# A change to a kernel

A Trainium2 kernel in raw Bass. Each change is traced through the code before it is run; then its result is given, and at the end why.

## The inputs

From the reference program:

~~~python
kernel_name = 'mk_adj_preln_d2_adj_128_8f1b4a'
~~~

The reference program's inputs, by name, type and shape:

~~~text
x: float32 [16, 1024, 128]
adj: float32 [1024, 1024]
L0_gnn_weight: float32 [128, 128]
L0_gnn_bias: float32 [128]
L1_gnn_w3_w: float32 [128, 256]
L1_gnn_w3_b: float32 [128]
L1_gnn_u3_w: float32 [128, 128]
L1_gnn_u3_b: float32 [128]
L1_gnn_w4_w: float32 [128, 256]
L1_gnn_w4_b: float32 [128]
L1_gnn_w5_w: float32 [128, 256]
L1_gnn_w5_b: float32 [128]
L1_gnn_u5_w: float32 [128, 128]
L1_gnn_u5_b: float32 [128]
~~~

## The kernel

This version passes the check below. Parts that the changes do not touch are left out, as marked.

~~~python
import concourse.bass as bass
from concourse import mybir
from contextlib import ExitStack
def gnn_kernel(nc, x, adj, w0, b0, w3, b3, u3, c3, w4, b4, w5, b5, u5, c5, out):
    F32 = mybir.dt.float32
    F16 = mybir.dt.float16
    I32 = mybir.dt.int32
    ACT = mybir.ActivationFunctionType
    ALU = mybir.AluOpType
    BATCHES, NODES, D = x.shape
    P = 128
    BLOCKS = NODES // P
    HALF = NODES // 2
    HB = BLOCKS // 2
# ... lines 15 to 18 left out
    EPS = 1e-5
    K_A0, K_S1, K_S2, K_A1, K_S3, K_B1, K_S4 = range(7)
# ... lines 21 to 27 stand in the diff
    SIDES = (slice(0, 4, 3), slice(1, 3))
    SCALE16 = 1024.0
# ... lines 30 to 41 left out
    with ctx:
# ... lines 43 to 50 left out
        t_hi = sb("t_hi", [P, KS, HB, HALF], F16)
        t_lo = sb("t_lo", [P, KS, HB, HALF], F16)
# ... lines 53 to 58 left out
        ones = sb("ones", [P, P])
        block_max = sb("block_max", [P, BLOCKS])
        tops = sb("tops", [P, 2])
        top_diag = sb("top_diag", [P, 2, P])
        top = sb("top", [P, 2])
# ... lines 64 to 84 left out
        t2_rows = s16[:, :, :, :].rearrange("p s q n -> p (s q n)").bitcast(F32).rearrange(
            "p (b q k) -> p b q k", b=HB, k=HB)
        nx_hi = sb("nx_hi", [P, 8, HB, D], F16)
        nx_lo = sb("nx_lo", [P, 8, HB, D], F16)
        ny_hi = sb("ny_hi", [P, 8, HB, D], F16)
# ... lines 90 to 98 stand in the diff
        m_hi = sb("m_hi", [P, 4, HALF], F16)
        m_lo = sb("m_lo", [P, 4, HALF], F16)
        rh = sb("rh", [P, 4, HALF])
        m_sum = rh
# ... lines 103 to 108 stand in the diff
        rstd = two("rstd", [P, 2 * BLOCKS])
        var_eps = two("var_eps", [P, 2 * BLOCKS])
        newton = two("newton", [P, 2 * BLOCKS])
        shift = two("shift", [P, 2 * BLOCKS])
        ps_a, ps_b, ps_c = bank("ps_a"), bank("ps_b"), bank("ps_c")
# ... lines 114 to 117 left out
        L_BANK = {0: ps_v[0], 3: ps_v[1], 2: ps_u[0], 1: ps_u[1]}
        END_BANK = {0: ps_u[0], 3: ps_u[1], 2: ps_u[2], 1: ps_a}
# ... lines 120 to 125 stand in the diff
        b0_in = sem("b0_in")
        adj_in_done = [sem(f"adj_in_done{k}") for k in range(BLOCKS)]
# ... lines 128 to 130 left out
        top_ready = sem("top_ready")
# ... lines 132 to 135 left out
        wT_done = sem("wT_done")
        w_hi_done = sem("w_hi_done")
        w_lo_done = sem("w_lo_done")
        bias_done = sem("bias_done")
        adjT_done = sem("adjT_done")
        t_sum_done = sem("t_sum_done")
        t_hi_done = sem("t_hi_done")
        t_lo_done = sem("t_lo_done")
# ... lines 144 to 151 left out
        prod_done = sem("prod_done")
# ... lines 153 to 155 left out
        l0_done = sem("l0_done")
        end_done = sem("end_done")
        evac_done = sem("evac_done")
        m_hi_done = sem("m_hi_done")
# ... lines 160 to 166 left out
        n_hi_done = [sem(f"n_hi_done{layer}") for layer in range(2)]
        c_done = sem("c_done")
        m_lo_done = sem("m_lo_done")
# ... lines 170 to 177 left out
        x1_ready = sem("x1_ready")
# ... lines 179 to 181 left out
        n_sum_done = [sem(f"n_sum_done{layer}") for layer in range(2)]
        n_lo_done = [sem(f"n_lo_done{layer}") for layer in range(2)]
# ... lines 184 to 187 left out
        def quarter(t, q):
            return t[:, HB * q:HB * (q + 1), :]
        def flat(t):
            return t.rearrange("p b d -> p (b d)")
        def rows(t, b0_, k0):
# ... lines 193 to 200 stand in the diff
            layer(0, 0)
            layer(0, 1)
# ... lines 203 to 227 left out
            return ROUNDS * p + 2 + 2 * t + slot + (slot + 1 if t == END and not final(p) else 0)
        def g_layer(p, slot):
# ... lines 230 to 235 stand in the diff
        def sums_made(s):
            p, t, slot = step_of(s)
# ... lines 238 to 240 left out
        def moments(e, p, layer, slot):
# ... lines 242 to 244 left out
            def wait_apart(done):
                e.wait_ge(op, c + done)
                e.sem_inc(moment_asked, 1)
# ... lines 248 to 271 left out
                e.tensor_tensor(r[:, :], r[:, :], t[:, :], op=ALU.mult).then_inc(op, 1)
            e.wait_ge(op, c + MOMENT_OPS - 1)
# ... lines 274 to 282 stand in the diff
                if p > 1:
# ... lines 284 to 293 stand in the diff
        block = ctx.enter_context(nc.Block())
        @block.sync
        def _(sp):
            def batches(p, slot):
                return slice(4 * p + 2 * slot, 4 * p + 2 * slot + 2)
# ... lines 299 to 305 stand in the diff
                             x_dram[:, batches(p, slot), :]).then_inc(x_loaded[n % 4], 16)
            def store(p, slot):
                n = n_layer(p, slot)
                sp.wait_ge(out_ready, 2 * n + 2)
                sp.dma_start(out_dram[:, batches(p, slot), :],
                             xr[n % 4].rearrange("p (n b) d -> p n (b d)", n=2)
                             ).then_inc(stored[n % 4], 16)
            def turn(p, t, slot, g):
                s, e = n_step(p, t, slot), n_sum(p, t, slot)
                if t == 0 and slot == 0:
                    for k in range(2):
                        sp.wait_ge(first_in[1][k], 4 * 16 * (p + 1))
# ... lines 318 to 395 left out
        def _(pool):
# ... lines 397 to 401 left out
            def scale_weights():
# ... lines 403 to 422 left out
                for w, by, also in ((WZR, GATES, m_inv[:, :]), (WR, GATES, m_inv[:, :]), (WV, CAND, m_inv[:, :]),
                                    (UZR, GATES, 1.0 / SCALE16), (UV, CAND, 1.0 / SCALE16)):
                    last = nc.gpsimd.tensor_scalar(w_raw[:, w, :], w_raw[:, w, :], w_scale[:, by:by + 1], also,
# ... lines 426 to 437 left out
        def _(pe):
            pe.wait_ge(ident_done, 2)
            def transpose_rows(k, js=range(HB)):
                for j in js:
                    unit = HB * T_RANK[k] + j
# ... lines 443 to 449 stand in the diff
                    for i in range(HB):
                        last = nc.tensor.transpose(ps_adj[unit % len(ps_adj)][:, i * P:(i + 1) * P],
                                                   T_ROWS[k][:, j, :, i], ident[:, :])
# ... lines 453 to 458 stand in the diff
                last.then_inc(wT_done, 1)
            def block_product(k, a_hi, a_lo, js=range(HB)):
                opens, o = k in OPENS, P_BANK[k]
                for j in js:
                    for n, (a, b) in enumerate(((a_hi, t_hi), (a_hi, t_lo), (a_lo, t_hi))):
                        last = nc.tensor.matmul(o[:, :], a[:, PLACE[k], j, :], b[:, k, j, :],
                                                start=(opens and j == 0 and n == 0), stop=(j == HB - 1 and n == 2),
                                                skip_group_check=not opens)
# ... lines 467 to 473 stand in the diff
                elif k == K_S2:
                    pe.wait_ge(evac_done, 3 * g + 1)
                elif k == K_S3:
                    pe.wait_ge(evac_done, 3 * g + 2)
                elif k == K_B1:
# ... lines 479 to 484 stand in the diff
                n = n_layer(p, slot)
                if js[0] == 0:
                    bank_free(g_layer(p, slot), k)
                    pe.wait_ge(n_hi_done[0], split_count(n, k))
                    pe.wait_ge(n_lo_done[0], split_count(n, k))
                block_product(k, ny_hi, ny_lo, js)
            def rest_of_layer(p, slot):
                layer_product(p, slot, K_S1)
                layer_product(p, slot, K_S2)
                layer_product(p, slot, K_A1, range(HB // 2))
                layer_product(p, slot, K_S3)
                layer_product(p, slot, K_A1, range(HB // 2, HB))
                layer_product(p, slot, K_B1)
# ... lines 498 to 503 stand in the diff
                    pe.wait_ge(n_lo_done[1], split_count(n, k))
# ... lines 505 to 518 left out
            def r_product(g, q):
                pe.wait_ge(m_hi_done, 4 * g + POS[q] + 1)
                pe.wait_ge(m_lo_done, 4 * g + POS[q] + 1)
                product(U_BANK[q], WR, m_hi, m_lo, q, start=False).then_inc(r_done, 1)
            def z_product(s, q):
                pe.wait_ge(r_ready, 4 * s + POS[q] + 1)
                product(U_BANK[q], WZR, m_hi, m_lo, q, start=False, reopen=True).then_inc(z_done, 1)
            def v_product(s, q):
                if 4 * s + POS[q] >= 2:
                    pe.wait_ge(cand_ready, 4 * s + POS[q] - 1)
                product(V_BANK[q], WV, m_hi, m_lo, q, stop=False)
                pe.wait_ge(rh_hi_done, 4 * s + POS[q] + 1)
                pe.wait_ge(rh_lo_done, 4 * s + POS[q] + 1)
# ... lines 532 to 539 stand in the diff
                    nc.tensor.matmul(out_block, m_hi[:, q, c], w_hi[:, L0, :], start=True, stop=False)
# ... lines 541 to 584 stand in the diff
                    v_product(s, 2)
                    v_product(s, 1)
                    rest_of_layer(p, slot)
            def step(p, t, slot):
                g, s, before = g_step(p, t, slot), n_step(p, t, slot), layer_before(p, t, slot)
                step_product(p, t, slot, K_A0)
# ... lines 591 to 593 left out
                else:
                    if s > 0:
                        pe.wait_ge(cand_ready, 4 * s)
                        pe.wait_ge(z_ready, 4 * s)
                    for q in QUARTERS:
                        layer_out(*before, q)
                step_product(p, t, slot, K_S1)
                step_product(p, t, slot, K_S2)
                step_product(p, t, slot, K_A1)
                step_product(p, t, slot, K_S3)
# ... lines 604 to 608 left out
                if before is not None:
                    pe.wait_ge(x1_ready, 4 * n_layer(*before) + 4)
# ... lines 611 to 634 left out
            for q in QUARTERS:
                pe.wait_ge(h_ready, 2 * s + 1 + POS[q] // 2)
                for k in range(HB):
                    last = nc.tensor.transpose(END_BANK[q][:, k * P:(k + 1) * P], h[1][:, q, k * P:(k + 1) * P],
                                               ident[:, :])
                last.then_inc(end_done, 1)
        @block.scalar
        def _(act):
            act.dma_start(w_raw[:, L0, :], w0).then_inc(w0_in, 16)
            nc.scalar.preload_act_table(ACT.Sigmoid)
            act.wait_ge(adj_in_done[HB - 1], 16)
            for n, w in enumerate((w3, w4, w5)):
                act.dma_start(w_in[:, 2 * n:2 * n + 2, :], w.rearrange("o (a c) -> o a c", a=2)
                              ).then_inc(weights_in, 16)
            for k, w in ((UZR, u3), (UV, u5)):
                act.dma_start(w_raw[:, k, :], w).then_inc(weights_in, 16)
# ... lines 651 to 661 stand in the diff
                act.wait_ge(w0_in, 16)
                nc.scalar.activation(w_hi[:, L0, :], w_raw[:, L0, :], ACT.Identity, scale=top_scale[:, 1:2]
                                     ).then_inc(w_hi_done, 1)
            def round_turned_weights():
                act.wait_ge(wT_done, 1)
                nc.scalar.activation(w_hi[:, 1:5, :].rearrange("p k d -> p (k d)"), ps_u[0][:, :], ACT.Copy)
                nc.scalar.activation(w_hi[:, 5, :], ps_u[1][:, 0:D], ACT.Copy).then_inc(w_hi_done, 1)
            def ysc_free(p, layer, slot):
                if layer == 0 and slot == 0 and p > 0:
                    act.wait_ge(n_lo_done[1], 4 * n_layer(p - 1, 1) + 4)
                elif layer == 0 and slot == 1:
                    act.wait_ge(n_lo_done[0], 4 * n_layer(p, 0) + 4)
# ... lines 674 to 677 left out
            def normalise(p, layer, slot, quarters=range(4)):
                n = n_layer(p, slot)
                act.wait_ge(moment_op[layer], MOMENT_OPS * (n + 1))
                if quarters[0] == 0:
                    ysc_free(p, layer, slot)
                source = xr[n % 4]
                for q in quarters:
                    for b in range(HB * q, HB * (q + 1)):
                        last = nc.scalar.activation(ysc[:, b, :], source[:, b, :], ACT.Relu,
                                                    bias=shift[slot][:, b:b + 1], scale=rstd[slot][:, b:b + 1])
                    last.then_inc(y_ready[layer], 1)
            def round_n(p, layer, slot, part):
                n, dest = n_layer(p, slot), (ny_hi, nx_hi)[layer]
                rows4 = ysc[:, :, :].rearrange("p (q b) d -> p q (b d)", q=4)
                dest8 = dest[:, :, :, :].rearrange("p k b d -> p k (b d)")
                if part < 2:
                    act.wait_ge(y_ready[layer], 4 * n + 2 * part + 2)
                else:
                    act.wait_ge(n_sum_done[layer], 4 * n + part + 1)
# ... lines 697 to 703 stand in the diff
                                     ).then_inc(h16_hi_done, 1)
            def round_s(p, t, slot, part):
                e = n_sum(p, t, slot)
                act.wait_ge(s_done, 4 * e + 2 * part + 2)
                for k in ((K_S1, K_S2), (K_S3, K_S4))[part]:
                    if e > 0:
                        act.wait_ge(turned_hi[k], 16 * e)
                nc.scalar.activation(s16_hi[:, 2 * part:2 * part + 2, :], state_sum[:, 2 * part:2 * part + 2, :],
                                     ACT.Copy).then_inc(s16_hi_done, 1)
            def evacuate(g, s, n, order=STEP_ORDER):
                k, q = ((K_A0, 0), (K_S2, 1), (K_S3, 3))[n]
# ... lines 715 to 725 stand in the diff
                    act.wait_ge(c_done, 3 * g + {0: 1, 3: 2, 1: 3}[q])
                    source = m_sum[:, q, :]
                nc.scalar.activation(m_hi[:, q, :], source, ACT.Copy, scale=M_SCALE).then_inc(m_hi_done, 1)
            def candidate(s, q):
                act.wait_ge(v_done, 4 * s + POS[q] + 1)
                nc.scalar.activation(cand[:, q, :], V_BANK[q][:, :], ACT.Tanh,
                                     bias=bias[:, BV:BV + 1], scale=w_inv[:, CAND:CAND + 1]).then_inc(cand_ready, 1)
            def sigmoid_r(s, q):
                act.wait_ge(r_done, 4 * s + POS[q] + 1)
# ... lines 735 to 743 left out
            def round_rh(s, q):
                act.wait_ge(rh_done, 4 * s + POS[q] + 1)
                nc.scalar.activation(rh_hi[:, q, :], rh[:, q, :], ACT.Copy).then_inc(rh_hi_done, 1)
            def layer(p, slot):
                g = g_layer(p, slot)
                if p == 0 and slot == 0:
                    normalise(0, 0, 0)
# ... lines 751 to 791 stand in the diff
                    s = n_step(p - 1, t, other)
# ... lines 793 to 795 left out
                    evacuate(g, s + 1, 0, LAYER_ORDER)
# ... lines 797 to 816 left out
            def step(p, t, slot):
# ... lines 818 to 902 left out
                if steps_ahead(p, t, slot, 3, 1):
                    round_n(p + 1, 0, 0, 3)
                if steps_ahead(p, t, slot, END, 1):
                    round_n(p + 1, 1, 0, 3)
# ... lines 907 to 912 stand in the diff
                candidate(s, q)
        @block.vector
        def _(dve):
            def block_top(b):
                dve.wait_ge(adj_in_done[b], 16)
                last = nc.vector.tensor_reduce(block_max[:, b:b + 1], adj_in[:, b, :], axis=mybir.AxisListType.X,
                                               op=ALU.max, apply_absolute_value=True)
                if b == BLOCKS - 1:
                    last.then_inc(top_op, 1)
            def top_factors():
# ... lines 923 to 929 left out
                dve.wait_ge(ident_done, 2)
# ... lines 931 to 939 stand in the diff
                                        ALU.mult, ALU.max).then_inc(top_op, 1)
# ... lines 941 to 947 left out
                nc.vector.tensor_scalar(l0_inv[:, :], top_inv[:, 0:1], 2.0 ** -M_EXP, top_inv[:, 1:2],
                                        ALU.mult, ALU.mult).then_inc(top_ready, 1)
            def sum_rows(k):
                if k == K_S1:
                    dve.wait_ge(adjT_done, HB)
                    nc.vector.tensor_sub(A11, A21, A11).then_inc(t_sum_done, 1)
                elif k == K_S2:
# ... lines 955 to 970 stand in the diff
                        ).then_inc(t_lo_done, 1)
            def sum_weights():
                dve.wait_ge(weights_in, 5 * 16)
                nc.vector.tensor_add(w_raw[:, WZR:WV + 1, :], w_in[:, 0:6:2, :], w_in[:, 1:6:2, :]
                                     ).then_inc(w_sum, 1)
                dve.wait_ge(w_sum, 1)
                nc.vector.tensor_sub(w_raw[:, WZR, :], w_raw[:, WZR, :], w_raw[:, WR, :]).then_inc(w_sum, 1)
                dve.wait_ge(w_sum, 2)
                nc.vector.tensor_reduce(w_max[:, :], w_raw[:, WZR:UV + 1, :], axis=mybir.AxisListType.X, op=ALU.max,
                                        apply_absolute_value=True).then_inc(w_maxed, 1)
# ... lines 981 to 985 left out
            def rest_weights():
                dve.wait_ge(w_hi_done, 1)
                nc.vector.scalar_tensor_tensor(out=w_lo[:, L0, :], in0=w_raw[:, L0, :], scalar=top_scale[:, 1:2],
                                               in1=w_hi[:, L0, :], op0=ALU.mult, op1=ALU.subtract
                                               ).then_inc(w_lo_done, 1)
# ... lines 991 to 995 left out
            def statistics0(p, slot):
                n = n_layer(p, slot)
                source = xr[n % 4]
                dve.wait_ge(x_loaded[n % 4], 16 * (n // 4 + 1))
                for b in range(2 * BLOCKS):
                    last = nc.vector.bn_stats(stats[slot][:, b, :], source[:, b, :])
                last.then_inc(stats_done[0], 1)
            def bias_x(p, slot):
                n = n_layer(p, slot)
                dve.wait_ge(b0_in, 16)
                dve.wait_ge(y_ready[0], 4 * n + 4)
                nc.vector.tensor_add(xr[n % 4], xr[n % 4], b0_rows[:, :].unsqueeze(1).to_broadcast([P, 2 * BLOCKS, D])
                                     ).then_inc(x_biased, 1)
            def layer_sum(p, slot):
                n = n_layer(p, slot)
                x1 = xr[n % 4]
                dve.wait_ge(x_biased, n + 1)
                def quarter_stats(q):
                    dve.wait_ge(x1_ready, 4 * n + POS[q] + 1)
                    for b in range(HB * q, HB * (q + 1)):
                        last = nc.vector.bn_stats(stats[slot][:, b, :], x1[:, b, :])
                    if POS[q] == 3:
                        last.then_inc(stats_done[1], 1)
                for k, q in enumerate(QUARTERS):
                    dve.wait_ge(l0_done, 4 * n + POS[q] + 1)
                    nc.vector.scalar_tensor_tensor(out=flat(quarter(x1, q)), in0=L_BANK[q][:, :], scalar=l0_inv[:, :],
                                                   in1=flat(quarter(x1, q)), op0=ALU.mult, op1=ALU.add
                                                   ).then_inc(x1_ready, 1)
                    if k > 0:
                        quarter_stats(QUARTERS[k - 1])
                quarter_stats(QUARTERS[3])
            def rest_n(p, layer, slot, part):
                n, hi, lo = n_layer(p, slot), (ny_hi, nx_hi)[layer], (ny_lo, nx_lo)[layer]
# ... lines 1029 to 1040 stand in the diff
                if 0 in parts:
                    dve.wait_ge(n_lo_done[layer], 4 * n + 2)
                    if layer == 0:
                        dve.wait_ge(y_ready[0], 4 * n + 4)
                    nc.vector.tensor_add(b1, b0_, b1).then_inc(done, 1)
                    nc.vector.tensor_sub(b0_, a0, b0_).then_inc(done, 1)
                if 1 in parts:
                    dve.wait_ge(done, 4 * n + 1)
                    nc.vector.tensor_sub(a0, b1, a0).then_inc(done, 1)
                    dve.wait_ge(done, 4 * n + 3)
                    nc.vector.tensor_sub(a1, a1, a0).then_inc(done, 1)
            def first_h(p, slot):
                for k in range(2):
                    part = (slice(None), slice(2 * k, 2 * k + 2), slice(None))
                    dve.wait_ge(first_in[slot][k], 4 * 16 * (p + 1))
                    nc.vector.tensor_add(h[slot][part], h16_hi[slot][part], h16_lo[slot][part]
                                         ).then_inc(h_first_done, 1)
            def sum_m(g, q, order=STEP_ORDER):
                k, bank_in, evac = {0: (K_A1, ps_b, 1), 3: (K_S3, ps_c, 3), 1: (K_S4, ps_c, 2)}[q]
                dve.wait_ge(evac_done, 3 * g + evac)
# ... lines 1061 to 1068 stand in the diff
                part = (slice(None), SIDES[side], slice(None))
                dve.wait_ge(cand_ready, 4 * s + 2 * side + 2)
                nc.vector.scalar_tensor_tensor(out=cand[part], in0=cand[part], scalar=SCALE16, in1=h[slot][part],
# ... lines 1072 to 1074 left out
                nc.vector.tensor_mul(cand[part], cand[part], z[part]).then_inc(zdiff_done, 1)
                dve.wait_ge(zdiff_done, 2 * s + side + 1)
                nc.vector.tensor_add(h[slot][part], h[slot][part], cand[part]).then_inc(h_ready, 1)
            def rest_h16(s, slot, side):
                part = (slice(None), SIDES[side], slice(None))
# ... lines 1080 to 1108 left out
            def output(p, slot, high, batch):
                n = n_layer(p, slot)
                x1 = xr[n % 4][:, BLOCKS * batch:BLOCKS * (batch + 1), :].rearrange("p b d -> p (b d)")
                part = (n16_hi if high else n16_lo)[slot][:, 2 * batch:2 * batch + 2, :, :].rearrange("p q b d -> p (q b d)")
                dve.wait_ge((end_hi_in if high else end_lo_in)[batch], 2 * 16 * (n + 1))
                if high:
                    dve.wait_ge(out_lo_ready, 2 * n + batch + 1)
                nc.vector.scalar_tensor_tensor(out=x1, in0=part, scalar=1.0 / SCALE16, in1=x1, op0=ALU.mult,
                                               op1=ALU.add).then_inc(out_ready if high else out_lo_ready, 1)
            def layer(p, slot):
                g = g_layer(p, slot)
                if p == 0 and slot == 0:
                    statistics0(0, 0)
                    for b in range(BLOCKS):
                        block_top(b)
# ... lines 1124 to 1172 stand in the diff
                    s, e = n_step(p - 1, t, other), n_sum(p - 1, t, other)
                    if slot == 1:
                        rest_n(p, 0, 1, 2)
# ... lines 1176 to 1198 left out
            def step(p, t, slot):
# ... lines 1200 to 1293 left out
                if p > 0 and t == 1 and slot == 0:
                    for high in (False, True):
                        for batch in range(2):
                            output(p - 1, 1, high, batch)
                if first0 and p == 0:
# ... lines 1299 to 1304 stand in the diff
            new_state(s, 1, 1)
            for q in QUARTERS:
                dve.wait_ge(end_done, POS[q] + 1)
# ... lines 1308 to 1328 left out
~~~

## The check

Each version is built for the chip and then run in the instruction-level simulator with its race detector on. The run must end, and the outputs must be finite and agree with the reference within bounds. A version can fail by a data race, a semaphore race, a deadlock, NaN or inf, wrong values, a read of memory that it has not written, or a refusal by the build. The simulator fills memory that was never written with NaN and refuses most reads of bytes that still belong to an earlier tile.

## Change 1, to the kernel above

~~~diff
--- before.py
+++ after.py
@@ -21,7 +21,9 @@
     KS = 7
     STEP_ORDER = (K_A0, K_S1, K_S2, K_A1, K_S3, K_B1, K_S4)
     LAYER_ORDER = (K_A0, K_S1, K_S2, K_S3, K_A1, K_B1, K_S4)
-    START_ORDER = (K_A0, K_A1, K_S1, K_S2, K_S3, K_B1, K_S4)
+    K_Y12 = KS
+    DIRECT = ((0, K_A0, K_A1), (2, K_A0, K_A1), (3, K_Y12, K_S4), (1, K_Y12, K_S4))
+    DIRECT_RANK = {0: 0, 2: 1, 3: 2, 1: 3}
     PLACE = {K_A0: 0, K_A1: 1, K_B1: 3, K_S2: 4, K_S4: 5, K_S3: 6, K_S1: 7}
     QUARTERS = (0, 3, 2, 1)
     POS = {0: 0, 3: 1, 2: 2, 1: 3}
@@ -90,9 +92,6 @@
         ny_lo = sb("ny_lo", [P, 8, HB, D], F16)
         n16_hi = [ny_hi[:, 4 * k:4 * k + 4, :, :] for k in range(2)]
         n16_lo = [ny_lo[:, 4 * k:4 * k + 4, :, :] for k in range(2)]
-        w_room = nx_hi[:, :, :, :].rearrange("p k b d -> p (k b d)").bitcast(F32)
-        w_raw = w_room[:, 0:6 * D].rearrange("p (k d) -> p k d", d=D)
-        w_in = w_room[:, 6 * D:12 * D].rearrange("p (k d) -> p k d", d=D)
         xr = [sb(f"xr{k}", [P, 2 * BLOCKS, D])[:, :, :] for k in range(3)]
         xr.append(area[:, 3, :, :].rearrange("p q n -> p (q n)").rearrange("p (b d) -> p b d", d=D))
         ysc = sb("ysc", [P, 2 * BLOCKS, D])
@@ -103,6 +102,8 @@
         cand = rh
         rh_hi = sb("rh_hi", [P, 4, HALF], F16)
         rh_lo = sb("rh_lo", [P, 4, HALF], F16)
+        w_raw, w_in = (half[:, :, :].rearrange("p q n -> p (q n)").bitcast(F32)[:, 0:6 * D].rearrange(
+            "p (k d) -> p k d", d=D) for half in (rh_hi, rh_lo))
         stats = two("stats", [P, 2 * BLOCKS, 6])
         mean = two("mean", [P, 2 * BLOCKS])
         gap = two("gap", [P, 2 * BLOCKS])
@@ -120,6 +121,8 @@
         ps_adj = ps_u + ps_v
         P_BANK = {K_A0: ps_a, K_S1: ps_c, K_S2: ps_a, K_A1: ps_b, K_S3: ps_a, K_B1: ps_a, K_S4: ps_c}
         OPENS = (K_A0, K_S1, K_A1)
+        def direct_bank(g, q):
+            return (ps_a, ps_b, ps_c)[(DIRECT_RANK[q] + g) % 3]
         w0_in = sem("w0_in")
         weights_in = sem("weights_in")
         biases_in = sem("biases_in")
@@ -193,8 +196,10 @@
             return t[:, b0_:b0_ + HB, :].rearrange("p b (q k) -> p b q k", k=BLOCKS)[:, :, :, k0:k0 + HB]
         A11, A12 = rows(adj_in, 0, 0), rows(adj_in, 0, HB)
         A21, A22 = rows(adj_in, HB, 0), rows(adj_in, HB, HB)
-        T_ROWS = {K_A0: A11, K_A1: A12, K_S4: A22, K_S1: A11, K_S2: t2_rows, K_S3: A21, K_B1: A12}
-        T_ORDER = (K_A0, K_A1, K_S4, K_S1, K_S2, K_S3, K_B1)
+        T_ROWS = {K_A0: A11, K_A1: A12, K_Y12: A21, K_S4: A22, K_S1: A11, K_S2: t2_rows, K_S3: A21, K_B1: A12}
+        T_ORDER = (K_A0, K_A1, K_Y12, K_S4, K_S1, K_S2, K_S3, K_B1)
+        T_PLACE = {k: k for k in range(KS)}
+        T_PLACE[K_Y12] = K_B1
         T_RANK = {k: n for n, k in enumerate(T_ORDER)}
         T_SUMMED = {K_S1: 1, K_S2: 2, K_S3: 3, K_B1: 4}
         def all_rounds(layer, step):
@@ -230,6 +235,8 @@
             return slot if p == 0 else ROUNDS * (p - 1) + 10 + 2 * slot
         def made(g, k, order=STEP_ORDER):
             return KS * g + order.index(k) + 1
+        def made_direct(g, q):
+            return KS * (g + 1) if DIRECT_RANK[q] == 3 else KS * g + DIRECT_RANK[q] + 1
         def step_of(s):
             p, rest = divmod(s, 2 * STEPS)
             return p, rest // 2, rest % 2
@@ -274,9 +281,7 @@
             e.tensor_tensor(shift[slot][:, :], mean[slot][:, :], r[:, :], op=ALU.mult).then_inc(op, 1)
         def n_place_free(e, p, layer, slot, part):
             ks = ((K_A0, K_A1), (K_B1,), (K_S1, K_S2), (K_S3, K_S4))[part]
-            if layer == 0 and slot == 1 and p == 0:
-                e.wait_ge(prod_done, max(made(0, k, START_ORDER) for k in ks))
-            elif layer == 0 and slot == 1:
+            if layer == 0 and slot == 1 and p > 0:
                 e.wait_ge(prod_done, max(made(g_layer(p, 0), k, LAYER_ORDER) for k in ks))
             elif layer == 0 and p > 0:
                 e.wait_ge(prod_done, KS * (g_layer(p - 1, 1) + 1))
@@ -284,10 +289,7 @@
                     e.wait_ge(out_ready, 4 * (p - 1))
             elif layer == 1 and slot == 0 and p > 0:
                 e.wait_ge(prod_done, max(made(g_step(p - 1, END, 1), k) for k in ks))
-            elif layer == 1 and slot == 0:
-                e.wait_ge(wT_done, 1)
-                e.wait_ge(w_lo_done, 1)
-            elif layer == 1:
+            elif layer == 1 and slot == 1:
                 e.wait_ge(prod_done, max(made(g_step(p, 0, 0), k) for k in ks))
                 if part < 2:
                     e.wait_ge(first_in[0][part], 4 * 16 * (p + 1))
@@ -299,7 +301,7 @@
             def load_x(p, slot):
                 n = n_layer(p, slot)
                 if n == 3:
-                    sp.wait_ge(t_lo_done, KS * HB)
+                    sp.wait_ge(t_lo_done, (KS + 1) * HB)
                 if n >= 4:
                     sp.wait_ge(stored[n % 4], 16 * (n // 4))
                 sp.dma_start(xr[n % 4].rearrange("p (n b) d -> p n (b d)", n=2),
@@ -443,7 +445,7 @@
                     if k in T_SUMMED:
                         pe.wait_ge(t_sum_done, T_SUMMED[k])
                     else:
-                        pe.wait_ge(adj_in_done[j + (HB if k == K_S4 else 0)], 16)
+                        pe.wait_ge(adj_in_done[j + (HB if k in (K_Y12, K_S4) else 0)], 16)
                     if unit >= len(ps_adj):
                         pe.wait_ge(t_hi_done, unit - len(ps_adj) + 1)
                         pe.wait_ge(t_lo_done, unit - len(ps_adj) + 1)
@@ -453,6 +455,7 @@
                     last.then_inc(adjT_done, 1)
             def transpose_weights():
                 pe.wait_ge(w_scaled, 1)
+                pe.wait_ge(t_lo_done, (KS + 1) * HB)
                 for k in range(1, 6):
                     last = nc.tensor.transpose(ps_u[k // 5][:, (k - 1) % 4 * D:((k - 1) % 4 + 1) * D],
                                                w_raw[:, k, :], ident[:, :])
@@ -467,7 +470,9 @@
                 if js[-1] == HB - 1:
                     last.then_inc(prod_done, 1)
             def bank_free(g, k):
-                if k == K_A0 and g > 0:
+                if k == K_A0 and g == 2:
+                    pe.wait_ge(m_lo_done, 4 * g)
+                elif k == K_A0 and g > 0:
                     pe.wait_ge(m_lo_done, 4 * (g - 1) + 1 + POS[2])
                 elif k == K_S1 and g > 0:
                     pe.wait_ge(c_done, 3 * g)
@@ -479,6 +484,24 @@
                     pe.wait_ge(evac_done, 3 * g + 3)
                 elif k == K_S4:
                     pe.wait_ge(c_done, 3 * g + 2)
+            def direct_product(g, q):
+                o = direct_bank(g, q)
+                if g == 0 and DIRECT_RANK[q] == 3:
+                    pe.wait_ge(m_lo_done, 1)
+                elif g == 1:
+                    pe.wait_ge(m_lo_done, DIRECT_RANK[q] + 2)
+                batch = q // 2
+                for half, k in enumerate(DIRECT[DIRECT_RANK[q]][1:]):
+                    pe.wait_ge(t_hi_done, HB * (T_RANK[k] + 1))
+                    pe.wait_ge(t_lo_done, HB * (T_RANK[k] + 1))
+                    pe.wait_ge(n_hi_done[0], 4 * g + 2 * batch + 2)
+                    pe.wait_ge(n_lo_done[0], 4 * g + 2 * batch + 2)
+                    for j in range(HB):
+                        for n, (a, b) in enumerate(((ny_hi, t_hi), (ny_hi, t_lo), (ny_lo, t_hi))):
+                            last = nc.tensor.matmul(o[:, :], a[:, 4 * g + q - q % 2 + half, j, :],
+                                                    b[:, T_PLACE[k], j, :], start=(half == 0 and j == 0 and n == 0),
+                                                    stop=(half == 1 and j == HB - 1 and n == 2))
+                last.then_inc(prod_done, KS - 3 if DIRECT_RANK[q] == 3 else 1)
             def split_count(n, k):
                 return 4 * n + {K_A0: 1, K_A1: 1, K_B1: 2, K_S1: 3, K_S2: 3, K_S3: 4, K_S4: 4}[k]
             def layer_product(p, slot, k, js=range(HB)):
@@ -498,6 +521,9 @@
                 layer_product(p, slot, K_S4)
             def step_product(p, t, slot, k):
                 bank_free(g_step(p, t, slot), k)
+                if p == 0 and t == 0 and slot == 0:
+                    pe.wait_ge(t_hi_done, HB * (T_RANK[k] + 1))
+                    pe.wait_ge(t_lo_done, HB * (T_RANK[k] + 1))
                 if t == 0:
                     n = n_layer(p, slot)
                     pe.wait_ge(n_hi_done[1], split_count(n, k))
@@ -532,8 +558,8 @@
                 product(V_BANK[q], UV, rh_hi, rh_lo, q, start=False).then_inc(v_done, 1)
             def layer_out(p, slot, q):
                 g, n = g_layer(p, slot), n_layer(p, slot)
-                pe.wait_ge(m_hi_done, 4 * g + POS[q] + 1)
-                pe.wait_ge(m_lo_done, 4 * g + POS[q] + 1)
+                pe.wait_ge(m_hi_done, 4 * g + (4 if p == 0 else POS[q] + 1))
+                pe.wait_ge(m_lo_done, 4 * g + (4 if p == 0 else POS[q] + 1))
                 for k in range(HB):
                     c = slice(k * P, (k + 1) * P)
                     out_block = L_BANK[q][:, k * D:(k + 1) * D]
@@ -541,44 +567,39 @@
                     nc.tensor.matmul(out_block, m_hi[:, q, c], w_lo[:, L0, :], start=False, stop=False)
                     last = nc.tensor.matmul(out_block, m_lo[:, q, c], w_hi[:, L0, :], start=False, stop=True)
                 last.then_inc(l0_done, 1)
-            def transposed(k):
-                pe.wait_ge(t_hi_done, HB * (T_RANK[k] + 1))
-                pe.wait_ge(t_lo_done, HB * (T_RANK[k] + 1))
             def layer(p, slot):
                 if p == 0 and slot == 0:
                     transpose_rows(K_A0)
                     transpose_rows(K_A1, range(1))
                     pe.wait_ge(top_op, 4)
-                    nc.tensor.matmul(ps_a[:, 0:2 * P], ones[:, :], top_diag[:, :, :].rearrange("p k n -> p (k n)"),
+                    nc.tensor.matmul(ps_c[:, 0:2 * P], ones[:, :], top_diag[:, :, :].rearrange("p k n -> p (k n)"),
                                      start=True, stop=True).then_inc(top_spread, 1)
                     transpose_rows(K_A1, range(1, HB))
+                    direct_product(0, 0)
+                    transpose_rows(K_Y12)
+                    pe.wait_ge(top_ready, 1)
+                    direct_product(0, 2)
                     transpose_rows(K_S4)
-                    transposed(K_A0)
-                    pe.wait_ge(top_ready, 1)
-                    layer_product(0, 0, K_A0)
+                    direct_product(0, 3)
                     transpose_rows(K_S1)
-                    transposed(K_A1)
-                    layer_product(0, 0, K_A1)
-                    transpose_rows(K_S2)
-                    transposed(K_S1)
-                    layer_product(0, 0, K_S1)
-                    transpose_rows(K_S3)
-                    transposed(K_S2)
-                    layer_product(0, 0, K_S2)
-                    transpose_rows(K_B1)
-                    transposed(K_S3)
-                    layer_product(0, 0, K_S3)
-                    transposed(K_B1)
-                    layer_product(0, 0, K_B1)
-                    layer_product(0, 0, K_S4)
-                    transpose_weights()
+                    direct_product(0, 1)
+                    transpose_rows(K_S2, range(2))
                 elif p == 0:
-                    layer_product(0, 1, K_A0)
-                    pe.wait_ge(w_hi_done, 2)
-                    pe.wait_ge(w_lo_done, 2)
+                    direct_product(1, 0)
+                    pe.wait_ge(w_hi_done, 1)
+                    pe.wait_ge(w_lo_done, 1)
+                    pe.wait_ge(t_hi_done, HB * (T_RANK[K_S1] + 1) + 2)
+                    pe.wait_ge(t_lo_done, HB * (T_RANK[K_S1] + 1) + 2)
                     for q in QUARTERS:
                         layer_out(0, 0, q)
-                    rest_of_layer(0, 1)
+                    direct_product(1, 2)
+                    direct_product(1, 3)
+                    pe.wait_ge(x1_ready, 4)
+                    transpose_rows(K_S2, range(2, HB))
+                    transpose_rows(K_S3)
+                    direct_product(1, 1)
+                    transpose_rows(K_B1)
+                    transpose_weights()
                 else:
                     s = n_step(p - 1, END, 0) if slot == 1 else n_step(p - 1, END - 1, 1)
                     layer_product(p, slot, K_A0)
@@ -651,11 +672,13 @@
             for n, v in enumerate((b3, c3, b4, b5, c5)):
                 act.dma_start(bias_in[:, n:n + 1], v.rearrange("(d a) -> d a", a=1)).then_inc(biases_in, 16)
             act.dma_start(b0_rows[:, :], b0.partition_broadcast(P)).then_inc(b0_in, 16)
-            def round_rows(k):
-                for j in range(HB):
+            def round_rows(k, js=range(HB)):
+                for j in js:
                     unit = HB * T_RANK[k] + j
                     act.wait_ge(adjT_done, unit + 1)
-                    nc.scalar.activation(t_hi[:, k, :, j * P:(j + 1) * P],
+                    if k == K_B1 and j == 0:
+                        act.wait_ge(prod_done, 2 * KS)
+                    nc.scalar.activation(t_hi[:, T_PLACE[k], :, j * P:(j + 1) * P],
                                          ps_adj[unit % len(ps_adj)][:, :].rearrange("p (i q) -> p i q", q=P),
                                          ACT.Identity, scale=top_scale[:, 0:1]).then_inc(t_hi_done, 1)
             def round_weights():
@@ -697,7 +720,10 @@
                 n_place_free(act, p, layer, slot, part)
                 at = ((slice(0, 2), slice(0, 2)), (slice(3, 4), slice(3, 4)) if layer == 0 else
                       (slice(2, 4), slice(2, 4)), (slice(0, 4, 3), slice(4, 8, 3)), (slice(1, 3), slice(5, 7)))[part]
-                nc.scalar.activation(dest8[:, at[1], :], rows4[:, at[0], :], ACT.Copy).then_inc(n_hi_done[layer], 1)
+                if layer == 0 and p == 0:
+                    at = (slice(2 * part, 2 * part + 2), slice(4 * slot + 2 * part, 4 * slot + 2 * part + 2))
+                nc.scalar.activation(dest8[:, at[1], :], rows4[:, at[0], :], ACT.Copy
+                                     ).then_inc(n_hi_done[layer], 2 if layer == 0 and p == 0 else 1)
             def round_h(s, slot, side):
                 act.wait_ge(h_ready, 2 * s + side + 1)
                 nc.scalar.activation(h16_hi[slot][:, SIDES[side], :], h[slot][:, SIDES[side], :], ACT.Copy
@@ -715,11 +741,14 @@
                 act.wait_ge(prod_done, made(g, k, order))
                 if s > 0:
                     act.wait_ge(h_ready, 2 * (s - 1) + 1 + POS[q] // 2)
-                if g > 0:
+                if g > 2:
                     act.wait_ge(m_lo_done, 4 * (g - 1) + POS[q] + 1)
                 nc.scalar.activation(m_sum[:, q, :], ps_a[:, :], ACT.Copy).then_inc(evac_done, 1)
             def round_m(g, q, order=STEP_ORDER):
-                if q == 2:
+                if g < 2:
+                    act.wait_ge(prod_done, made_direct(g, q))
+                    source = direct_bank(g, q)[:, :]
+                elif q == 2:
                     act.wait_ge(prod_done, made(g, K_B1, order))
                     source = ps_a[:, :]
                 else:
@@ -751,41 +780,36 @@
                     act.wait_ge(top_ready, 1)
                     round_rows(K_A0)
                     round_n(0, 0, 0, 0)
+                    round_rows(K_A1)
                     round_n(0, 0, 0, 1)
-                    round_rows(K_A1)
+                    round_rows(K_Y12)
                     round_rows(K_S4)
-                    round_n(0, 0, 0, 2)
-                    round_n(0, 0, 0, 3)
                     round_weights()
+                    round_m(g, 0)
+                    normalise(0, 0, 1, range(2))
+                    round_m(g, 2)
+                    round_n(0, 0, 1, 0)
                     round_rows(K_S1)
-                    evacuate(g, 0, 0, START_ORDER)
-                    round_rows(K_S2)
+                    normalise(0, 0, 1, range(2, 4))
+                    round_m(g, 3)
+                    round_n(0, 0, 1, 1)
+                    round_m(g, 1)
+                elif p == 0:
+                    round_m(g, 0)
+                    for j in range(HB):
+                        round_rows(K_S2, [j])
+                        if j == 1:
+                            round_m(g, 2)
+                            round_m(g, 3)
+                            normalise(0, 1, 0, range(2))
                     round_rows(K_S3)
-                    evacuate(g, 0, 1, START_ORDER)
+                    normalise(0, 1, 0, range(2, 4))
+                    round_n(0, 1, 0, 0)
+                    round_m(g, 1)
+                    round_n(0, 1, 0, 1)
                     round_rows(K_B1)
-                    normalise(0, 0, 1)
-                    evacuate(g, 0, 2, START_ORDER)
-                    round_m(g, 0, START_ORDER)
-                    round_n(0, 0, 1, 0)
-                    round_m(g, 3, START_ORDER)
-                    round_m(g, 2, START_ORDER)
-                    round_n(0, 0, 1, 1)
-                    round_n(0, 0, 1, 2)
-                    round_m(g, 1, START_ORDER)
                     round_turned_weights()
-                    round_n(0, 0, 1, 3)
                     act.wait_ge(bias_done, 1)
-                elif p == 0:
-                    evacuate(g, 0, 0)
-                    evacuate(g, 0, 1, LAYER_ORDER)
-                    evacuate(g, 0, 2, LAYER_ORDER)
-                    round_m(g, 0, LAYER_ORDER)
-                    round_m(g, 3, LAYER_ORDER)
-                    normalise(0, 1, 0)
-                    round_n(0, 1, 0, 0)
-                    round_n(0, 1, 0, 1)
-                    round_m(g, 2, LAYER_ORDER)
-                    round_m(g, 1, LAYER_ORDER)
                     round_n(0, 1, 0, 2)
                 else:
                     t, other = (END, 0) if slot == 1 else (END - 1, 1)
@@ -907,6 +931,7 @@
                 if first0 and p == 0:
                     round_n(p, 1, 1, 0)
                     round_n(p, 1, 1, 1)
+            act.sem_inc(evac_done, 6)
             all_rounds(layer, step)
             s = n_step(GROUPS - 1, END, 1)
             for q in (3, 2, 1):
@@ -931,9 +956,8 @@
                 for k in range(2):
                     nc.vector.tensor_scalar(top_diag[:, k, :], ident[:, :], tops[:, k:k + 1], None, ALU.mult
                                             ).then_inc(top_op, 1)
-                sum_rows(K_S1)
                 dve.wait_ge(top_spread, 1)
-                nc.vector.tensor_reduce(top[:, :], ps_a[:, 0:2 * P].rearrange("p (k n) -> p k n", k=2),
+                nc.vector.tensor_reduce(top[:, :], ps_c[:, 0:2 * P].rearrange("p (k n) -> p k n", k=2),
                                         axis=mybir.AxisListType.X, op=ALU.max).then_inc(top_op, 1)
                 dve.wait_ge(top_op, 5)
                 nc.vector.tensor_scalar(top_exp[:, :], top[:, :].bitcast(I32), 1.0 / EXP_UNIT, LEAST_EXP,
@@ -955,16 +979,17 @@
                     dve.wait_ge(t_sum_done, 1)
                     nc.vector.tensor_sub(t2_rows, A22, A11).then_inc(t_sum_done, 1)
                 elif k == K_S3:
+                    dve.wait_ge(adjT_done, 3 * HB)
                     nc.vector.tensor_sub(A21, A22, A21).then_inc(t_sum_done, 1)
                 else:
                     dve.wait_ge(adjT_done, 2 * HB)
                     dve.wait_ge(t_sum_done, 2)
                     nc.vector.tensor_sub(A12, A12, t2_rows).then_inc(t_sum_done, 1)
-            def rest_rows(k):
-                for j in range(HB):
+            def rest_rows(k, js=range(HB)):
+                for j in js:
                     unit = HB * T_RANK[k] + j
                     dve.wait_ge(t_hi_done, unit + 1)
-                    part = (slice(None), k, slice(None), slice(j * P, (j + 1) * P))
+                    part = (slice(None), T_PLACE[k], slice(None), slice(j * P, (j + 1) * P))
                     nc.vector.scalar_tensor_tensor(
                         out=t_lo[part], in0=ps_adj[unit % len(ps_adj)][:, :].rearrange("p (i q) -> p i q", q=P),
                         scalar=top_scale[:, 0:1], in1=t_hi[part], op0=ALU.mult, op1=ALU.subtract
@@ -1029,12 +1054,14 @@
                 rows4 = ysc[:, :, :].rearrange("p (q b) d -> p q (b d)", q=4)
                 hi8 = hi[:, :, :, :].rearrange("p k b d -> p k (b d)")
                 lo8 = lo[:, :, :, :].rearrange("p k b d -> p k (b d)")
-                dve.wait_ge(n_hi_done[layer], 4 * n + part + 1)
+                dve.wait_ge(n_hi_done[layer], 4 * n + (2 * part + 2 if layer == 0 and p == 0 else part + 1))
                 n_place_free(dve, p, layer, slot, part)
                 at = ((slice(0, 2), slice(0, 2)), (slice(3, 4), slice(3, 4)) if layer == 0 else
                       (slice(2, 4), slice(2, 4)), (slice(0, 4, 3), slice(4, 8, 3)), (slice(1, 3), slice(5, 7)))[part]
+                if layer == 0 and p == 0:
+                    at = (slice(2 * part, 2 * part + 2), slice(4 * slot + 2 * part, 4 * slot + 2 * part + 2))
                 nc.vector.tensor_sub(lo8[:, at[1], :], rows4[:, at[0], :], hi8[:, at[1], :]
-                                     ).then_inc(n_lo_done[layer], 1)
+                                     ).then_inc(n_lo_done[layer], 2 if layer == 0 and p == 0 else 1)
             def sum_n(p, layer, slot, parts=range(2)):
                 n, done = n_layer(p, slot), n_sum_done[layer]
                 a0, a1, b0_, b1 = (flat(quarter(ysc, q)) for q in range(4))
@@ -1061,8 +1088,10 @@
                 dve.wait_ge(prod_done, made(g, k, order))
                 nc.vector.tensor_add(m_sum[:, q, :], bank_in[:, :], m_sum[:, q, :]).then_inc(c_done, 1)
             def rest_m(g, q):
-                dve.wait_ge(m_hi_done, 4 * g + POS[q] + 1)
+                dve.wait_ge(m_hi_done, 4 * g + (DIRECT_RANK if g < 2 else POS)[q] + 1)
                 source = ps_a[:, :] if q == 2 else m_sum[:, q, :]
+                if g < 2:
+                    source = direct_bank(g, q)[:, :]
                 nc.vector.scalar_tensor_tensor(out=m_lo[:, q, :], in0=source, scalar=M_SCALE, in1=m_hi[:, q, :],
                                                op0=ALU.mult, op1=ALU.subtract).then_inc(m_lo_done, 1)
             def new_state(s, slot, side):
@@ -1124,49 +1153,40 @@
                     top_factors()
                     rest_rows(K_A0)
                     rest_n(0, 0, 0, 0)
+                    rest_rows(K_A1)
                     rest_n(0, 0, 0, 1)
-                    rest_rows(K_A1)
-                    sum_n(0, 0, 0)
+                    statistics0(0, 1)
+                    rest_rows(K_Y12)
+                    rest_rows(K_S4)
+                    rest_weights()
+                    rest_m(g, 0)
+                    sum_rows(K_S1)
+                    rest_m(g, 2)
                     sum_rows(K_S2)
-                    rest_rows(K_S4)
-                    rest_n(0, 0, 0, 2)
-                    rest_n(0, 0, 0, 3)
                     rest_rows(K_S1)
-                    sum_rows(K_S3)
-                    statistics0(0, 1)
-                    rest_weights()
-                    rest_rows(K_S2)
-                    sum_rows(K_B1)
-                    rest_rows(K_S3)
-                    sum_weights()
-                    rest_rows(K_B1)
-                    sum_m(g, 0, START_ORDER)
-                    rest_m(g, 0)
-                    sum_m(g, 3, START_ORDER)
                     rest_n(0, 0, 1, 0)
                     rest_m(g, 3)
+                    rest_n(0, 0, 1, 1)
+                    bias_x(0, 0)
+                    rest_m(g, 1)
+                    sum_weights()
+                elif p == 0:
+                    rest_m(g, 0)
+                    rest_rows(K_S2, range(2))
+                    layer_sum(0, 0)
                     rest_m(g, 2)
-                    rest_n(0, 0, 1, 1)
-                    sum_n(0, 0, 1)
-                    sum_m(g, 1, START_ORDER)
-                    rest_n(0, 0, 1, 2)
+                    sum_rows(K_S3)
+                    rest_m(g, 3)
+                    sum_rows(K_B1)
+                    rest_rows(K_S2, range(2, HB))
+                    rest_rows(K_S3)
                     rest_m(g, 1)
+                    rest_n(0, 1, 0, 0)
+                    rest_n(0, 1, 0, 1)
+                    rest_rows(K_B1)
+                    sum_n(0, 1, 0)
                     sum_biases()
                     rest_turned_weights()
-                    rest_n(0, 0, 1, 3)
-                elif p == 0:
-                    bias_x(0, 0)
-                    layer_sum(0, 0)
-                    sum_m(g, 0, LAYER_ORDER)
-                    sum_m(g, 3, LAYER_ORDER)
-                    rest_m(g, 0)
-                    rest_m(g, 3)
-                    rest_n(0, 1, 0, 0)
-                    rest_n(0, 1, 0, 1)
-                    rest_m(g, 2)
-                    sum_m(g, 1, LAYER_ORDER)
-                    rest_m(g, 1)
-                    sum_n(0, 1, 0)
                     rest_n(0, 1, 0, 2)
                 else:
                     t, other = (END, 0) if slot == 1 else (END - 1, 1)
@@ -1299,6 +1319,7 @@
                     rest_n(p, 1, 1, 0)
                     rest_n(p, 1, 1, 1)
                     sum_n(p, 1, 1)
+            dve.sem_inc(c_done, 6)
             all_rounds(layer, step)
             s, n = n_step(GROUPS - 1, END, 1), n_layer(GROUPS - 1, 1)
             new_state(s, 1, 0)
~~~

### Trace

1. The hunks in order.
- Orders: START_ORDER goes; `K_Y12`, `DIRECT`, `DIRECT_RANK` come.
- `w_raw`, `w_in` move from `nx_hi` to `rh_hi`, `rh_lo`.
- `direct_bank` rotates ps_a, ps_b, ps_c.
- `T_ROWS`, `T_ORDER` gain K_Y12 (A21), stored in K_B1's place.
- `made_direct` counts prod_done.
- `n_place_free` drops the p=0 waits, among them wT_done and w_lo_done.
- `load_x` waits for (KS+1)*HB; K_Y12 transposes wait for the A2x rows.
- `transpose_weights` gains a t_lo_done wait; `bank_free` gains a g == 2 case.
- `direct_product` is new; `step_product` gains t_hi/t_lo waits; `layer_out` waits for 4 at p == 0.
- PE `layer` at p=0 is rewritten; its waits for w_hi_done 2 and w_lo_done 2 go.
- `round_rows`, `round_n`, `evacuate`, `round_m` and ACT `layer` change; `act.sem_inc(evac_done, 6)` is added.
- DVE: the top reduce reads ps_c, `sum_rows`, `rest_rows`, `rest_n`, `rest_m` and `layer` change, p=0 layer-0 `sum_n` goes, `dve.sem_inc(c_done, 6)` is added.

2. Do the rotating banks get freed? For g=0 the quarters 0, 2, 3, 1 take a, b, c, a. Rank 3 waits m_lo_done 1, the reader of ps_a. For g=1 they take b, c, a, b, with waits 2, 3, 4, 5, which are the previous readers of b, c, a, b. DVE runs `rest_m` in the order 0, 2, 3, 1 both times, so the counts name the right quarters. The spread matmul in ps_c is read before top_ready, and PE waits top_ready before ranks 1 and 2. At g=2 `pe.wait_ge(m_lo_done, 4 * g)` is 8, everything. These banks are safe.

3. Does prod_done keep its totals? Three increments of 1 and one of KS-3=4 give 7 per layer. `made_direct` gives 1, 2, 3, 7 and 8, 9, 10, 14. Consistent. evac_done and c_done lose three per layer for two layers, and the added increments of 6 restore them.

4. Can Y12 be overwritten early in place K_B1? ACT waits `prod_done, 2 * KS` = 14 at j == 0, after the last direct product; t_lo follows t_hi_done. A21 is overwritten by sum_rows(K_S3) only after adjT_done 12, which covers Y12's units 8 to 11. Both close.

5. Are the new weight views clobbered? `w_raw` needs 6*D fp32 in rh_hi. The first round_rh follows rh_done, which follows r_product, behind the weight transposes on PE. MATMULs complete in program order on PE by the Trainium skill's TensorE page, so the bytes are free by then.

6. Units and L_BANK: ps_adj is ps_u (3 banks) followed by ps_v (2 banks). Before layer_out(0,0), PE waits t_hi_done and t_lo_done 4*5+2 = 22, covering units 0 to 21, so all the units written have been read. The next transposes wait x1_ready 4. No bank is reused early here.

7. Is m_hi still g=0's data at layer_out(0,0)? PE issues direct_product(1,0), then waits t_hi_done 22. ACT's `elif p == 0` starts with `round_m(g, 0)`, g=1, which waits only prod_done 8 and writes `m_hi[:, 0, :]`. Only afterwards does ACT run round_rows(K_S2, [0]) and [1], the units that bring t_hi_done to 22. So layer_out(0,0,0) reads g=1's m_hi. DVE likewise runs rest_m(1,0) before rest_rows(K_S2, range(2)). The write is ordered before the read, so this is not a race; slot 0's quarter 0 simply gets slot 1's product. A wrong value is certain if the run ends.

8. The removed waits on w_hi_done 2 and w_lo_done 2. `transpose_weights` now ends PE's layer(0,1), writing ps_u[0] (weights 1 to 4) and ps_u[1] (weight 5). ACT reads them in `nc.scalar.activation(..., ps_u[0][:, :], ACT.Copy)` after wT_done. What does PE do next? step(0,0,0): step_product K_A0, then the else branch, where `if s > 0` is skipped at s=0, and `layer_out(*before, q)` for 0, 3, 2, 1. L_BANK[2] is ps_u[0] and L_BANK[1] is ps_u[1], written with start=True.

9. Does anything between hold PE until the copies have read those banks? bank_free waits m_lo_done 8: rest_m(1,1), which DVE issues before rest_turned_weights. The t_hi/t_lo waits are 4. n_hi_done[1] and n_lo_done[1] need split_count 1: round_n and rest_n part 0, both placed before K_B1's rows and the turned weights. layer_out waits m_hi_done 8 and m_lo_done 8, from round_m(1,1) and rest_m(1,1), again earlier. The first count that follows the ACT copy is n_hi_done[1] = 3, from round_n(0,1,0,2), and K_S1 waits for it only after layer_out. Lines 591 to 593 are left out, but they are the other branch, as the else's own s > 0 test shows that s = 0 enters the else.

10. So PE's write of ps_u[0] and ps_u[1] is unordered with ACT's read. The PSUM page says TensorE writing while ScalarE reads the same bank and quadrant raises an error, and software must guard it by bank. K_A0's matmuls and two earlier quarters may usually delay PE, but delay is not an order. This is a real hazard in the first step.

11. Now n_sum_done[0]. sum_n gives 4 increments per layer call. The p=0 calls sum_n(0,0,0) and sum_n(0,0,1) are gone, without any compensating increment. At p=1, n=2, `dve.wait_ge(done, 4 * n + 1)` needs 9, while the first two additions make 2. ACT's round_n(1,0,0,3) needs 12. Nothing supplies 8, so the run would hang at group 1's layer-0 `sum_n`. xr[3] and `n >= 4` show that later groups exist.

12. Weighing. Three faults are found. Step 7's wrong values show only in a finished run. Step 11's hang is certain but lies at the second group's layer. Step 10's race lies earlier, at the first step of group 0, and no printed semaphore orders it, so the race detector should meet it first. The hang is the strongest rival, should the detector miss the overlap. The forecast is a data race on ps_u[0]/ps_u[1].

Verdict before the run: it fails with a data race (chance of passing: 3 in 100).

### Result

The version failed with a data race.

~~~text
PsumBankConflict: PSUM bank conflict (core 0): PE WRITE(ps_u0) and the earlier Activation READ(ps_u0) both use PSUM bank 3, partitions 0-31, and nothing orders them: the earlier instruction is Activation instruction #108 and engine PE is only synchronized with Activation instructions through #107.
Prior Instruction I-11695 : ACT Activation wait:S[wT_done]>=1 out=[dt.float16@w_hi_set+128:[[768, 128], [1, 512]]] in=[dt.float32@ps_u0_set:[[512, 128], [1, 512]], 0, 1, 0] func=ActivationFunctionType.Copy 
Current Instruction I-2858 :  PE Matmult wait:S[m_lo_done]>=8 out=[dt.float32@ps_u0_set:[[512, 128], [1, 128]]] in=[dt.float16@w_hi_set:[[768, 128], [1, 128]], dt.float16@m_hi_set+1024:[[2048, 128], [1, 128]]] start_tensor_calc=True stop_tensor_calc=False tile_size=(128, 128) tile_position=(0, 0) 
~~~

## Trying a fix

Steps 8 to 10 found it: ps_u0 is ACT's `wT_done` read, and PE's `m_lo_done>=8` matmul at m_hi offset 1024 is `layer_out(0, 1, 2)`. Waits for w_hi_done 2 and w_lo_done 2 must precede `layer_out`; steps 7 and 11 name two more faults, also mended.

~~~diff
--- before.py
+++ after.py
@@ -617,4 +617,7 @@
                         pe.wait_ge(cand_ready, 4 * s)
                         pe.wait_ge(z_ready, 4 * s)
+                    else:
+                        pe.wait_ge(w_hi_done, 2)
+                        pe.wait_ge(w_lo_done, 2)
                     for q in QUARTERS:
                         layer_out(*before, q)
@@ -796,8 +799,9 @@
                     round_m(g, 1)
                 elif p == 0:
-                    round_m(g, 0)
                     for j in range(HB):
                         round_rows(K_S2, [j])
                         if j == 1:
+                            act.wait_ge(l0_done, 1)
+                            round_m(g, 0)
                             round_m(g, 2)
                             round_m(g, 3)
@@ -1172,6 +1176,6 @@
                     sum_weights()
                 elif p == 0:
+                    rest_rows(K_S2, range(2))
                     rest_m(g, 0)
-                    rest_rows(K_S2, range(2))
                     layer_sum(0, 0)
                     rest_m(g, 2)
@@ -1321,4 +1325,5 @@
                     sum_n(p, 1, 1)
             dve.sem_inc(c_done, 6)
+            dve.sem_inc(n_sum_done[0], 8)
             all_rounds(layer, step)
             s, n = n_step(GROUPS - 1, END, 1), n_layer(GROUPS - 1, 1)
~~~

Both turned-weight readers finish before PE reuses ps_u; neither needs later PE work. `round_m(1, 0)` now follows `l0_done` 1, and m_hi_done 5 carries that order to `rest_m(1, 0)`. Both engines first finish the two K_S2 units behind count 22, so no cycle forms. The 8 restores the two dropped `sum_n` calls. The main risk is a wait in a left-out line, such as one guarding adj_in's bytes, that relied on the old start order. Chance of passing: 77 in 100.

The patched version passed the check.

The run confirms that the patched version passes in the simulator; it was not run on a chip. The new waits put both readers of the turned weights before the first step's `layer_out`, which cures the `ps_u` conflict. By the printed lines, waits straight after `transpose_weights()` would give the same order; that place was not run. That w_lo_done 2 marks the second reader rests on the left-out body of `rest_turned_weights`. The `round_m` and `n_sum_done[0]` hunks were not run alone, so no run shows that either is needed; the case for them is the reading in steps 7 and 11.

## Why change 1 failed

The deciding rule is the Trainium skill's, on its PSUM page: accesses by different engines to one bank and quadrant must be ordered by a semaphore. Before the change, the waits for w_hi_done 2 and w_lo_done 2 ahead of `layer_out(0, 0, q)` protected these banks.

A chip can be harmed: an overlap raises PSUM_COLLISION with wrong data, and an early matmul would overwrite weights not yet copied. How often the two would overlap on a chip was not measured.

The trace in hindsight. The forecast was right, by the real cause. Steps 8 to 10 decided it, and they hold: no count that PE passes before `layer_out` follows the Activation copies. Recounted: 4*5+2=22, 4*1+4=8, 4*2+1=9, 2*7=14.

The message settles step 9's inference about the unprinted branch lines: the first step does run `layer_out` for `before`=(0, 1). Step 11 assumes `sum_n` for layer 0 in group 1, whose calls are left out.

Steps 7 and 11 named two further faults, and the patched version mends both. No run stopped at either, so how each would show alone is not run.

To carry over. When a change moves the transposes that borrow a PSUM bank to a later place and removes waits there, check that the bank's next PE writer waits on a count raised after the last engine read of that bank, not merely on counts raised before it.
